# A change to a kernel

A Trainium2 kernel in raw Bass. Each change is traced through the code before it is run; then its result is given, and at the end why.

## The inputs

From the reference program:

~~~python
kernel_name = 'mk_conv_attn_hybrid_d2_conv_nhwc256_r4_748602'
~~~

The reference program's inputs, by name, type and shape:

~~~text
x: float32 [8, 16, 16, 64]
L0_conv_om_kernel: float32 [3, 3, 64, 27]
L0_conv_om_bias: float32 [27]
L0_conv_kernel: float32 [576, 64]
L0_conv_bias: float32 [1, 1, 1, 64]
L1_attn_ln_gamma: float32 [64]
L1_attn_ln_beta: float32 [64]
L1_attn_f_in_proj_w: float32 [256, 64]
L1_attn_f_conv_w: float32 [128, 1, 4]
L1_attn_f_conv_b: float32 [128]
L1_attn_f_x_proj_w: float32 [48, 128]
L1_attn_f_dt_proj_w: float32 [128, 16]
L1_attn_f_dt_proj_b: float32 [128]
L1_attn_f_A_log: float32 [128, 16]
L1_attn_f_D: float32 [128]
L1_attn_f_out_proj_w: float32 [64, 128]
L1_attn_b_in_proj_w: float32 [256, 64]
L1_attn_b_conv_w: float32 [128, 1, 4]
L1_attn_b_conv_b: float32 [128]
L1_attn_b_x_proj_w: float32 [48, 128]
L1_attn_b_dt_proj_w: float32 [128, 16]
L1_attn_b_dt_proj_b: float32 [128]
L1_attn_b_A_log: float32 [128, 16]
L1_attn_b_D: float32 [128]
L1_attn_b_out_proj_w: float32 [64, 128]
L1_ffn_W_gat: float32 [64, 16]
L1_ffn_att_src: float32 [4, 4]
L1_ffn_att_dst: float32 [4, 4]
L1_ffn_b_gat: float32 [16]
L1_ffn_ln_gamma: float32 [16]
L1_ffn_ln_beta: float32 [16]
L1_ffn_W1: float32 [4, 64, 128]
L1_ffn_b1: float32 [4, 128]
L1_ffn_W2: float32 [4, 128, 64]
L1_ffn_b2: float32 [4, 64]
L1_ffn_edge_index: int32 [2, 262144]
~~~

## The kernel

This version passes the check below. Parts that the changes do not touch are left out, as marked.

~~~python
from contextlib import ExitStack
import concourse.bass as bass
from concourse import mybir
P = 128
BATCH, HEIGHT, WIDTH, C = 8, 16, 16, 64
SEQ = HEIGHT * WIDTH
T = BATCH * SEQ
NT = T // P
K2 = 9
OM = 3 * K2
OMW = 32
DI, DS, DTR, TAPS = 128, 16, 16, 4
SEQP = SEQ + 2 * (TAPS - 1)
HALF = T // 2
EDGES = 262144
EPP = EDGES // P
LAST = T - 1
HI, LO = 32, 64
HALVED, QUARTER, TOP = EPP // 2, EPP // 4, 16
# ... lines 20 to 23 left out
CHUNKS = [(e, HCH) for e in range(0, LIST, HCH)]
SRC_BITS = 14
OWNER0 = P // 2
KEY0 = 1 << 24
NO_KEY = -float(1 << 26)
CAP = 56
W = 56
ROUNDS = CAP // 8
OMQ = 4
TPQ = NT // OMQ
DVE_TAPS = [5, 4] + [3] * (NT - 2)
NPO = T // P
W_AT = (0, 14, 28, 42, W)
WCH = len(W_AT) - 1
COUNT_AT, BASE_AT, TABLE_AT = (4, 7), 9, 13
HATS_AT = (2, 5, 8)
WC_MAX = max(b - a for a, b in zip(W_AT, W_AT[1:]))
POOL_NODES = 5
EARLY, MIDDLE = 2, 5
HEADS, EXP = 4, 4
HE = HEADS * EXP
ROW = HE + HEADS
FOLD = C + ROW
JB = 6
J_BANK = ((0, 6, 2), (6, 12, 3), (12, 16, 0))
J_GROUP = [0] * 6 + [1] * 6 + [2] * 4
WMAMBA = 2 * 8 * 16
# ... lines 51 to 56 stand in the diff
LEFT_COLUMN = 9 + (P // LW) * 33
LEFT_ROUND = 4 + 8 * LEFT_COLUMN
F32 = mybir.dt.float32
BF16 = mybir.dt.bfloat16
I32 = mybir.dt.int32
ALU = mybir.AluOpType
ACT = mybir.ActivationFunctionType
AX = mybir.AxisListType.X
class Link:
    def __init__(self, eng, sem):
        self.eng, self.sem, self.n = eng, sem, 0
    def __call__(self, ins):
        self.go(ins)
        self.wait()
    def go(self, ins):
        self.n += 1
        ins.then_inc(self.sem, 1)
    def wait(self):
        self.eng.wait_ge(self.sem, self.n)
def program(nc, a, out):
    with ExitStack() as ctx:
        def sb(name, shape, dt=F32):
            return ctx.enter_context(nc.sbuf_tensor(name, shape, dt))
        def sem(name):
            return ctx.enter_context(nc.semaphore(name))
        ps = ctx.enter_context(nc.psum_tensor("ps", [P, 8, 512], F32))
        def banks(lo, n, parts=P):
            return ps[0:parts, lo:lo + n, :].rearrange("p b n -> p (b n)")
        class Arena:
            def __init__(self, name, words):
                self.mem, self.words, self.top = sb(name, [P, words]), words, 0
            def __call__(self, n, dt=F32, parts=P):
                lo, words = self.top, n if dt != BF16 else (n + 1) // 2
                self.top += words
                assert self.top <= self.words, self.top
                v = self.mem[0:parts, lo:lo + words]
# ... lines 93 to 119 left out
        neg_a = [sb(f"neg_a{d}", [P, DS]) for d in range(2)]
# ... lines 121 to 191 left out
        ar = Arena("arena", 26800)
        one_hi = ar(HI * HCH, BF16).rearrange("p (v e) -> p v e", v=HI)
        one_lo = ar(LO * HCH, BF16).rearrange("p (v e) -> p v e", v=LO)
        s_buf = [ar(K2 * SEQ).rearrange("p (k y x) -> p k y x", k=K2, x=WIDTH)]
# ... lines 196 to 198 left out
        wy_end = ar.top
        ar.top = 0
# ... lines 201 to 204 left out
        first, second = ar(HALVED), ar(HALVED)
        x_dup = ar(NT * 2 * C).rearrange("p (t r c) -> p t r c", t=NT, r=2)
        assert ar.top <= (HI + LO) * HCH // 2
        ar.top = 0
        third, fourth = ar(QUARTER), ar(QUARTER)
        code, code_src, code_lo, code_hi = (ar(LIST, I32) for _ in range(4))
        counted = ar(LIST)
        ar.top = 0
        own1 = ar(CAP * P, BF16).rearrange("p (c q) -> p c q", c=CAP)
        look = ar(CAP * P, BF16).rearrange("p (c q) -> p c q", c=CAP)
        pay = ar(CAP * 2 * W, BF16).rearrange("p (c h w) -> p c h w", c=CAP, h=2)
        slot1 = ar(CAP * W, BF16).rearrange("p (c w) -> p c w", c=CAP)
        key_tmp = ar(KEYS + CAP, BF16)
        assert ar.top <= (HI + LO) * HCH // 2
        ar.top = wy_end
        cw_b = [ar(TAPS * DI).rearrange("p (k c) -> p k c", k=TAPS) for _ in range(2)]
        om_t = s_t[1].rearrange("p n q -> p (n q)")[:, 0:TPQ * P]
        ar.top = 0
        xnt = ar(BATCH * SEQP).rearrange("p (b s) -> p b s", b=BATCH)
        x0_at = ar.top
        xs, zs, dtv, uu = ([ar(T)] for _ in range(4))
        bc3 = [ar(T, BF16) for _ in range(2)]
        wg_t = xs[0][0:HE, 0:2 * C]
        loop_at = ar.top
        da = [ar(HALF) for _ in range(2)]
        hh = [ar(HALF) for _ in range(2)]
        gg = [ar(HALF) for _ in range(2)]
        x1_at = ar.top
        for x in (xs, zs, dtv, uu):
            x.append(ar(T))
        ar.top = loop_at
        sp_ln = [ar(T)]
        sp_c = [ar(T)]
        r1 = ar(T, parts=64)
        state_rows = ar.mem[C:C + 2 * DS, ar.top - T:ar.top]
        ar.top = 0
        vt = ar(T // 2)
        v_tok, d_tok = (ar(NT * C).rearrange("p (t c) -> p t c", t=NT) for _ in range(2))
        hid = [ar(HID * 8) for _ in range(2)]
        assert ar.top <= x0_at + 2 * T
        ar.top = x0_at + 2 * T
        a_e, b_e = (ar(HEADS * NPO * W).rearrange("p (h j w) -> p h j w", h=HEADS, j=NPO) for _ in range(2))
        eo = ar(NPO // 2 * EXP * C).rearrange("p (j e c) -> p j e c", j=NPO // 2, e=EXP)
        assert ar.top <= x1_at
        diff_t = b_e.rearrange("p h j w -> p (h j w)")[:, 0:T // 2]
        left_p = b_e.rearrange("p h j w -> p (h j w)")[:, 0:EXP * NPO * LW].rearrange("p (x j w) -> p x j w", x=EXP, j=NPO)
        ar.top = x1_at
        left_w = ar(HEADS * NPO * LW).rearrange("p (h j w) -> p h j w", h=HEADS, j=NPO)
        assert ar.top <= x1_at + T
        e_c = left_w.rearrange("p h j w -> p (h j w)")
        def chunk_products(wc):
            return prod[:, 0:HE * NPO * wc].rearrange("p (h x j w) -> p h x j w", h=HEADS, x=EXP, j=NPO)
        def chunk_exp(wc):
            return banks(2, 2)[:, 0:HEADS * NPO * wc].rearrange("p (h j w) -> p h j w", h=HEADS, j=NPO)
        def chunk_rows(wc):
            return nb_t[:, 0:ROW * wc].rearrange("p (r w) -> p r w", r=ROW)
        def chunk_weights(wc):
            return e_c[:, 0:HEADS * NPO * wc].rearrange("p (h j w) -> p h j w", h=HEADS, j=NPO)
        ar.top = x1_at + T
        prod = ar(HE * NPO * WC_MAX)
        ar.top = x1_at + 2 * T
        left_all = ar(P * (ROW + 1)).rearrange("p (e r) -> p e r", e=P)
        lk = ar(2 * P, I32).rearrange("p (a e) -> p a e", a=2)
        lkf = ar(2 * P).rearrange("p (a e) -> p a e", a=2)
# ... lines 269 to 272 left out
        xc = br(T, parts=C).rearrange("p (b q) -> p b q", b=BATCH)
        wx = br(NT * K2 * WIDTH).rearrange("p (t k x) -> p t k x", t=NT, k=K2)
        xn2 = wx.rearrange("p t k x -> p (t k x)")[:, 0:NT * 2 * C].rearrange("p (t r c) -> p t r c", t=NT, r=2)
        s2_at = br.top
        s_buf.append(br(K2 * SEQ).rearrange("p (k y x) -> p k y x", k=K2, x=WIDTH))
        s_rows = [b.rearrange("p k y x -> p k (y x)") for b in s_buf]
        br.top = 0
        own_end = CAP * P // 2
        br.top = s2_at - 512
        sp_ln.append(br(T))
        sp_c.append(br(T))
        assert br.top <= br.words
        br.top = 0
        cs = [br(HALF) for _ in range(2)]
        bx = br(HALF)
        assert br.top <= own_end
        br.top = 0
        b2_rest = br(EXP * C, parts=64)
        b2_part = br(EXP * C, BF16, parts=96)
        br.top = own_end
        resb = br(NPO * C).rearrange("p (j c) -> p j c", j=NPO)
        nb = br(W * ROW).rearrange("p (w r) -> p w r", w=W)
        res_t = nb.rearrange("p w r -> p (w r)")[:, 0:NPO // 2 * P].rearrange("p (a q) -> p a q", q=P)
        cs.append(br(NPO * C))
        t2 = cs[2].rearrange("p (j c) -> p j c", j=NPO)
        cs.append(sb("cs3", [P, HALF])[:])
        nb_t = br(ROW * WC_MAX)
        res_d = nc.dram_tensor("res_scratch", [T, C], F32).ap()
        tab_d = nc.dram_tensor("node_rows", [T, ROW], F32).ap()
        cnt_d = nc.dram_tensor("hist_scratch", [4, T], F32).ap()
        row_d = nc.dram_tensor("state_rows", [2, 2 * DS, T], F32).ap()
        left_d = nc.dram_tensor("left_scratch", [1, P * (ROW + 1)], F32).ap()
        names = """x_in xb_ready edge_in wconv_in gb_in wmamba_in cw_in wffn_in att_in pool_step xdup_in ident_ready const_ready dve_step act_step
            xt_ready stats_ready pair_ready var_ready std_ready gn_ready xhat_ready xhat2_ready xc_ready
            ompad_ready omt_psum omt_ready om_ready om_read off_ready abs_step wx_ready
            hat_ready s_ready s2_ready st_psum st_ready xk_psum xk_ready conv_out t1_ready
            onehot_ready onehot_used hist_ready hist_out hist_back
            ln_var ln_std res_ready res_out res_back xn_ready xn2_ready xnt_psum xnt_ready taps_ready
            xs_psum xs_ready z_psum z_ready dbc_psum hi_ready rest_ready mid_ready bc_ready dt_psum
            dtw_psum dtw_ready sp_relu sp_abs sp_exp sp_ln dt_ready uu_ready nega_ready diag_ready
            own_ready base_psum base_read pay_ready ell_psum idx_ready left_psum left_count left_known
            ell_read look_read rows_kept rows_out c_in0 c_in1 c_in2 c_in3 bx_in b_psum b_made bx_ready bx_put da_ready scan_ready last_ready g_ready g_used da_zero yg_ready
            fold_in fold_const fold_psum fold_ready rest_t_psum rest_t_ready b2_ready t2_psum stats2 t2_ready v_ready vt_psum vt_ready h_psum h_ready tab_out last_in nb_in0 nb_in1 nb_in2 nb_in3 e_in exp_ready
            hid_psum hid_ready eo_psum eo_read gate_ready
            left_step pause_step left_idx_ready left_row_in left_out left_in left_e left_exp late_ready out_ready out2_ready out_done""".split()
        s = {n: sem(n) for n in names}
        block = ctx.enter_context(nc.Block())
        PRE = ("f_", "b_")
        edge_v = a["edges"].rearrange("r (p e) -> r p e", p=P)
        @block.sync
        def _(sp):
            x_tiles = a["x"].rearrange("(t p) c -> p t c", p=P)
            for r in range(2):
                sp.dma_start(x_dup[:, :, r, :], x_tiles).then_inc(s["xdup_in"], 16)
            om_k = a["om_kernel"].rearrange("(y x) c n -> x c y n", x=3)
            for r in range(2):
                sp.dma_start(w_om2[C * r:C * r + C, :, 0:OM], om_k[r]).then_inc(s["wconv_in"], 16)
            sp.dma_start(w_om1[:, :, 0:OM], om_k[2]).then_inc(s["wconv_in"], 16)
            sp.dma_start(b_om[:], a["om_bias"].to_broadcast([P, OM])).then_inc(s["wconv_in"], 16)
            sp.dma_start(w_cv[:], a["kernel"].rearrange("(k c) n -> c k n", c=C)).then_inc(s["wconv_in"], 16)
            sp.dma_start(b_cv[:], a["bias"].to_broadcast([P, C])).then_inc(s["wconv_in"], 16)
            sp.dma_start(src_i, edge_v[0]).then_inc(s["edge_in"], 16)
            sp.dma_start(dst_i, edge_v[1]).then_inc(s["edge_in"], 16)
            sp.dma_start(x_tok[:], x_tiles).then_inc(s["x_in"], 16)
            for d, pre in enumerate(PRE):
                sp.dma_start(cw_b[d], a[pre + "conv_w"].to_broadcast([P, TAPS * DI])
                             .rearrange("p (k c) -> p k c", k=TAPS)).then_inc(s["cw_in"], 16)
                for r in range(2):
                    sp.dma_start(in_w[d][C * r:C * r + C, :], a[pre + "in_w"]).then_inc(s["cw_in"], 16)
            for d, pre in enumerate(PRE):
                sp.dma_start(vec[d][:], a[pre + "vec"]).then_inc(s["wmamba_in"], 16)
                sp.dma_start(xd_w[d][:], a[pre + "xd_w"]).then_inc(s["wmamba_in"], 16)
                for r in range(3):
                    sp.dma_start(xp_w[d][:, 32 * r:32 * r + 32], a[pre + "xp_w"][:, DTR:DTR + 2 * DS]).then_inc(s["wmamba_in"], 16)
                sp.dma_start(dp_w[d][:], a[pre + "dp_w"]).then_inc(s["wmamba_in"], 16)
                sp.dma_start(neg_a[d][:], a[pre + "a_log"]).then_inc(s["wmamba_in"], 16)
# ... lines 349 to 356 left out
            sp.dma_start(b2[:], a["b2"].to_broadcast([96, EXP * C])).then_inc(s["wffn_in"], 16)
            sp.dma_start(att[:].rearrange("p a n -> p (a n)"), a["att"].to_broadcast([P, 2 * HE])).then_inc(s["att_in"], 16)
            sp.dma_start(rows16[:].rearrange("p a n -> p (a n)"), a["rows16"].to_broadcast([P, 3 * HE])).then_inc(s["att_in"], 16)
            sp.dma_start(att_blk, a["att_blk"]).then_inc(s["fold_in"], 16)
            for d, pre in enumerate(PRE):
                sp.dma_start(o_wt[d], a[pre + "o_wt"]).then_inc(s["fold_in"], 16)
            for g in range(NT // TPQ):
                sp.wait_ge(s["res_ready"], g + 1)
                sp.dma_start(res_d.rearrange("(t p) c -> p t c", p=P)[:, TPQ * g:TPQ * g + TPQ], x_tok[:, TPQ * g:TPQ * g + TPQ]).then_inc(s["res_out"], 16)
            sp.wait_ge(s["res_out"], 16 * (NT // TPQ))
            sp.wait_ge(s["xn_ready"], NT // TPQ)
            sp.dma_start(resb, res_d.rearrange("(p j) c -> p j c", p=P)).then_inc(s["res_back"], 16)
            sp.wait_ge(s["hist_ready"], 1)
            sp.dma_start(cnt_d.rearrange("g (h l) -> (g h) l", l=LO), hist_s[:]).then_inc(s["hist_out"], 16)
            sp.wait_ge(s["hist_out"], 16)
            sp.dma_start(cnt4[:], cnt_d.rearrange("g (p j) -> p g j", p=P)).then_inc(s["hist_back"], 16)
            def row_of(n, i0):
                d, c0 = n // (2 * DS), (n // DS) % 2 * HALF
                return row_d[d, i0:i0 + 1, c0:c0 + HALF].to_broadcast([P, HALF])
            def b_row(grp):
                if grp:
                    sp.wait_ge(s["bx_put"], grp)
                n = GROUP * grp + GROUP - 1
                sp.dma_start(bx, row_of(n, n % DS)).then_inc(s["bx_in"], 16)
            def c_row(n):
                if n >= GROUP:
                    sp.wait_ge(s["g_ready"], n - GROUP + 3)
                sp.dma_start(cs[n % GROUP], row_of(n, DS + n % DS)).then_inc(s[f"c_in{n % GROUP}"], 16)
            for d in range(2):
                sp.wait_ge(s["rows_kept"], 2 * d + 2)
                sp.dma_start(row_d[d], state_rows).then_inc(s["rows_out"], 16)
                sp.wait_ge(s["rows_out"], 16 * d + 16)
                if d == 0:
                    b_row(0)
                    for n in (0, 1, 3):
                        c_row(n)
            sp.wait_ge(s["dt_ready"], 2)
            c_row(2)
            for n in range(GROUP, STATES):
                c_row(n)
                if n % GROUP == 0:
                    b_row(n // GROUP)
            sp.wait_ge(s["h_ready"], 3)
            sp.dma_start(tab_d.rearrange("(p j) r -> p j r", p=P), hrow[:]).then_inc(s["tab_out"], 16)
            sp.wait_ge(s["tab_out"], 16)
            sp.dma_start(last[:], tab_d[LAST:T, :].to_broadcast([P, ROW])).then_inc(s["last_in"], 16)
            out_v = out.rearrange("(p j) c -> p j c", p=P)
            sp.wait_ge(s["late_ready"], 1)
            sp.dma_start(out_v[:, NPO // 2:NPO], t2[:, NPO // 2:NPO]).then_inc(s["out_done"], 16)
            sp.wait_ge(s["out2_ready"], 1)
            sp.dma_start(out_v[:, 0:POOL_NODES], t2[:, 0:POOL_NODES]).then_inc(s["out_done"], 16)
            sp.wait_ge(s["out_ready"], 1)
            sp.dma_start(out_v[:, POOL_NODES:NPO // 2], t2[:, POOL_NODES:NPO // 2]).then_inc(s["out_done"], 16)
            sp.wait_ge(s["out_done"], 48)
        @block.gpsimd
        def _(g):
            k = Link(g, s["pool_step"])
            k(g.memset(ident[:], 0.0))
            k(g.affine_select(out=ident[:], in_=ident[:], compare_op=ALU.not_equal, fill=1.0, base=0,
                              pattern=[[-1, P]], channel_multiplier=1))
# ... lines 417 to 460 left out
            for i in range(NT):
                if i % TPQ == 0:
                    g.wait_ge(s["wx_ready"], i // TPQ + 1)
                if i >= 2:
                    g.wait_ge(s["st_psum"], 3 * i - 3)
                kk, nk = slice(DVE_TAPS[i], K2), K2 - DVE_TAPS[i]
                g.tensor_tensor(s_buf[i % 2][:, kk], wy[:, i, kk].unsqueeze(3).to_broadcast([P, nk, HEIGHT, WIDTH]),
                                wx[:, i, kk].unsqueeze(2).to_broadcast([P, nk, HEIGHT, WIDTH]), ALU.mult).then_inc(s["s2_ready"], 1)
                if i == 3:
                    g.wait_ge(s["const_ready"], 1)
                    g.wait_ge(s["cw_in"], 96)
                    tap_weights(0)
                elif i == 5:
                    tap_weights(1)
                elif i == 7:
                    g.wait_ge(s["wmamba_in"], WMAMBA)
                    for d in range(2):
                        g.tensor_tensor(diag_d[d][:], ident[:], vec[d][:, 2:3].to_broadcast([P, P]), ALU.mult).then_inc(s["diag_ready"], 1)
                        g.wait_ge(s["diag_ready"], d + 1)
            def own_b(grp):
                d, c0 = grp // (2 * GROUP), grp // GROUP % 2 * HALF
                g.wait_ge(s["bx_in"], 16 * grp + 16)
                g.tensor_tensor(bx, uu[d][:, c0:c0 + HALF], bx, ALU.mult).then_inc(s["bx_ready"], 1)
            def with_c(n):
                g.wait_ge(s["scan_ready"], n + 3)
                g.wait_ge(s[f"c_in{n % GROUP}"], 16 * (n // GROUP) + 16)
# ... lines 487 to 492 stand in the diff
                g.tensor_tensor(uu[d], dtv[d], xs[d], ALU.mult).then_inc(s["uu_ready"], 1)
                if d == 0:
                    g.wait_ge(s["uu_ready"], 1)
                    own_b(0)
            g.wait_ge(s["bc_ready"], 2)
            g.wait_ge(s["uu_ready"], 2)
            g.wait_ge(s["rows_out"], 32)
            for n in range(STATES - 1):
                with_c(n)
                if n % GROUP == GROUP - 1:
                    own_b(n // GROUP + 1)
            g.sem_inc(s["pause_step"], 1)
            g.wait_ge(s["left_known"], 1)
            rounds = g.value_load(nleft_i[0:1, 0:1], min_val=0, max_val=EPP)
            with g.If(rounds > 0):
                g.wait_ge(s["tab_out"], 16)
                with g.Fori(0, rounds) as r:
                    with g.Fori(0, 8) as c:
                        n = r * 8 + c
                        g.wait_ge(s["left_idx_ready"], n + 1)
                        g.wait_ge(s["pause_step"], n * 3 + 1)
                        g.tensor_tensor(pause[:, 0:1], pause[:, 2:3], pause[:, 2:3], ALU.add).then_inc(s["pause_step"], 1)
                        g.indirect_dma_start(out=left_row[:, 0:ROW], out_offset=None, in_=tab_d,
                                             in_offset=bass.IndirectOffsetOnAxis(ap=left_idx[:, 0:1], axis=0)).then_inc(s["left_row_in"], 16)
                        g.wait_ge(s["left_row_in"], n * 16 + 16)
                        g.wait_ge(s["pause_step"], n * 3 + 2)
# ... lines 519 to 539 left out
        def _(pe):
# ... lines 541 to 651 left out
                if i in COUNT_AT:
                    hist_chunk(COUNT_AT.index(i))
                elif i == BASE_AT:
                    owners_before()
                elif i == TABLE_AT:
                    slot_table()
            conv_tail(NT - 1)
            pe.wait_ge(s["left_count"], 1)
            pe.wait_ge(s["ell_read"], 1)
            pe.transpose(ps[0:1, 4, 3 * P:4 * P], nleft[:, 0:1], ident[:]).then_inc(s["left_psum"], 1)
            for i in range(NT):
                if i == NT - TPQ:
                    stream(LN_STREAM, 3)
                if i in (0, NT - TPQ):
                    pe.wait_ge(s["xn2_ready"], 1 + (i > 0))
                m = pe.transpose(ps[:, i // 4, (i % 4) * P:(i % 4) * P + P], xn2[:, i].rearrange("p r c -> p (r c)"), ident[:])
                if i in (NT - TPQ - 1, NT - 1):
                    m.then_inc(s["xnt_psum"], 1)
            pe.wait_ge(s["fold_ready"], 7)
            pe.wait_ge(s["wmamba_in"], WMAMBA)
            for d in range(2):
                pe.matmul(ps[:, 7, DI * d:DI * d + DI], xd_w[d][:], dp_w[d][:], start=True, stop=True).then_inc(s["dtw_psum"], 1)
            stream(COPY_STREAM, 5)
            pe.wait_ge(s["xnt_ready"], 4)
            pe.wait_ge(s["taps_ready"], 4)
            def project_x(d):
                for hf in range(2):
                    if d:
                        pe.wait_ge(s["rest_ready"], hf + 1)
                    for q in (2 * hf, 2 * hf + 1):
                        for j in range(TAPS // 2):
                            shift = 2 * j if d == 0 else TAPS + 1 - 2 * j
                            m = pe.matmul(ps[:, 4 * d + q, :], w_tap[d][:, j, :], xnt[:, 2 * q:2 * q + 2, shift:shift + SEQ],
                                          start=(j == 0), stop=(j == TAPS // 2 - 1))
                    m.then_inc(s["xs_psum"], 1)
                    if d == 0 and hf == 0:
                        pe.wait_ge(s["res_back"], 16)
                        pe.wait_ge(s["left_known"], 1)
                        for a2 in range(NPO // 2):
                            m = pe.transpose(ps[:, 4 + a2 // 4, P * (a2 % 4):P * (a2 % 4) + P],
                                             resb[:, 2 * a2:2 * a2 + 2, :].rearrange("p j c -> p (j c)"), ident[:])
                        m.then_inc(s["rest_t_psum"], 1)
            def project_z(d):
# ... lines 695 to 700 stand in the diff
                    for q in (2 * hf, 2 * hf + 1):
                        m = pe.matmul(ps[:, 4 * d + q, :], in_w[d][0:C, DI:2 * DI], xnt[0:C, 2 * q:2 * q + 2, TAPS - 1:TAPS - 1 + SEQ],
                                      start=True, stop=True)
                    m.then_inc(s["z_psum"], 1)
            def project_bc_dt(d):
                for hf in range(2):
                    pe.wait_ge(s["xs_ready"], 2 * d + hf + 1)
                    if d:
                        pe.wait_ge(s["sp_abs"], hf + 1)
                        pe.wait_ge(s["sp_relu"], hf + 1)
                    else:
                        pe.wait_ge(s["rest_t_ready"], 1)
                    for q in (2 * hf, 2 * hf + 1):
                        m = pe.matmul(ps[0:96, 4 - 4 * d + q, :], xp_w[d][:], xs[d][:, 512 * q:512 * q + 512], start=True, stop=True)
                    m.then_inc(s["dbc_psum"], 1)
                for hf in range(2):
                    for q in (2 * hf, 2 * hf + 1):
                        m = pe.matmul(ps[:, 4 * d + q, :], dt_w[d][:], xs[d][:, 512 * q:512 * q + 512], start=True, stop=True)
                    m.then_inc(s["dt_psum"], 1)
            project_x(0)
            pe.wait_ge(s["dtw_ready"], 2)
            project_bc_dt(0)
            project_x(1)
            project_bc_dt(1)
            project_z(0)
            project_z(1)
            def rows(n):
                d, hf = n // (2 * DS), n // DS % 2
                pe.wait_ge(s["scan_ready"], n + 1)
                for q in range(2):
                    m = pe.matmul(ps[:, 6 * (n % 2) + q, :], sel[:, n % DS:n % DS + 1].to_broadcast([96, P]),
                                  bc3[d][0:96, hf * HALF + 512 * q:hf * HALF + 512 * q + 512], start=True, stop=True)
                m.then_inc(s["b_psum"], 1)
            def add_state(n):
                if n == STATES - 1:
                    pe.wait_ge(s["last_ready"], 1)
                else:
                    pe.wait_ge(s["g_ready"], n + 3)
                for q in range(2):
                    m = pe.matmul(ps[:, 4 + q, :], ident[:], gg[n % 2][:, 512 * q:512 * q + 512], start=False, stop=True, skip_group_check=True)
                m.then_inc(s["g_used"], 1)
# ... lines 742 to 752 left out
            def out_forward(j):
                pe.matmul(token_out(j), zs[0][:, j:T:NPO], o_w[0][:], start=False, stop=True, skip_group_check=True)
# ... lines 755 to 768 left out
            for n in range(STATES):
                blk, i = n // DS, n % DS
                if n == 2 * DS:
# ... lines 772 to 776 left out
                elif i == 3 and blk:
                    pe.wait_ge(s["yg_ready"], blk)
# ... lines 779 to 788 left out
            add_state(STATES - 3)
            pe.wait_ge(s["scan_ready"], STATES + 1)
# ... lines 791 to 794 left out
            add_state(STATES - 2)
            add_state(STATES - 1)
            for j in range(early, NPO):
                out_backward(j, 0)
            pe.wait_ge(s["yg_ready"], 4)
# ... lines 800 to 842 left out
        def _(act):
# ... lines 844 to 849 left out
            for b in range(BATCH):
                f(xpad[C:P, b, 1:1 + HEIGHT, 0:WIDTH], ps[C:P, b // 2, (b % 2) * SEQ:(b % 2) * SEQ + SEQ].rearrange("p (y x) -> p y x", x=WIDTH),
                  ACT.Identity, scale=gnv[C:P, 1, b:b + 1], bias=gnv[C:P, 2, b:b + 1]).then_inc(s["xhat2_ready"], 1)
            act.wait_ge(s["xhat_ready"], BATCH)
            f(xc.rearrange("p b (y x) -> p b y x", x=WIDTH), xpad[0:C, :, 1:1 + HEIGHT, 1:1 + WIDTH], ACT.Copy).then_inc(s["xc_ready"], 1)
            f(pause[:, 3:4], ident[:, 0:1], ACT.Sigmoid)
            act.wait_ge(s["omt_psum"], 1)
            f(om_t, ps[:, 4, :], ACT.Copy).then_inc(s["omt_ready"], 1)
            def hats(q):
# ... lines 859 to 863 left out
                f(wx[:, ii], wx[:, ii], ACT.Relu, scale=-1.0, bias=1.0)
                act.wait_ge(s["abs_step"], 2 * q + 2)
                f(wy[:, ii], wy[:, ii], ACT.Relu, scale=-1.0, bias=1.0)
                f(msk[:, ii], om[:, ii, 2 * K2:OM], ACT.Sigmoid).then_inc(s["hat_ready"], 1)
            def xk_copy(n):
# ... lines 869 to 872 left out
                f(xk[b % 2][:, tau, 288 * hf:288 * hf + 288], ps[:, 7, 0:288], ACT.Copy).then_inc(s["xk_ready"], 1)
# ... lines 874 to 881 left out
            for i in range(NT):
                if i >= 2:
                    act.wait_ge(s["conv_out"], i - 1)
                for q in range(3):
                    n = 3 * i + q
                    act.wait_ge(s["st_psum"], n + 1)
                    f(s_t[i % 2][:, 6 * q:6 * q + 6, :].rearrange("p n q -> p (n q)"), banks(2 * (n % 2), 2)[:, 0:6 * P], ACT.Copy).then_inc(s["st_ready"], 1)
# ... lines 889 to 892 left out
                if i == NT - 2:
                    act.wait_ge(s["fold_psum"], 2)
                    f(wg_t, ps[0:HE, 7, 0:2 * C], ACT.Copy).then_inc(s["fold_ready"], 1)
                    for r in range(2):
                        rr, at = slice(C * r, C * r + C), FOLD * r + C
                        f(fold[rr, at:at + HE], ps[rr, 7, 192:192 + HE], ACT.Copy).then_inc(s["fold_ready"], 1)
# ... lines 899 to 902 left out
                if i == NT - 2:
                    act.wait_ge(s["fold_psum"], 3)
                    for r in range(2):
                        rr, at = slice(C * r, C * r + C), FOLD * r + C + HE
                        f(fold[rr, at:at + HEADS], ps[rr, 7, 192 + HE:192 + ROW], ACT.Copy).then_inc(s["fold_ready"], 1)
                elif i == NT - 1:
                    act.wait_ge(s["fold_psum"], 5)
                    for d in range(2):
                        f(o_w[d][:, C:FOLD], ps[:, 7, 256 + 32 * d:256 + 32 * d + ROW], ACT.Copy).then_inc(s["fold_ready"], 1)
            ln_root(5)
            act.wait_ge(s["s_ready"], NT)
            act.wait_ge(s["s2_ready"], NT)
            for part in range(2):
                sl = slice(0, NT - TPQ) if part == 0 else slice(NT - TPQ, NT)
                act.wait_ge(s["xn_ready"], 3 + part)
                f(xn2[:, sl, 0, :], x_tok[:, sl], ACT.Copy)
                f(xn2[:, sl, 1, :], x_tok[:, sl], ACT.Copy).then_inc(s["xn2_ready"], 1)
                if part == 0:
                    ln_root(6)
                    ln_root(7)
            act.wait_ge(s["gb_in"], 32)
            act.wait_ge(s["da_zero"], 1)
            for part in range(2):
                act.wait_ge(s["xnt_psum"], part + 1)
                bb = slice(0, 6) if part == 0 else slice(6, 8)
                for r in range(2):
                    rr = slice(C * r, C * r + C)
                    f(xnt[rr, bb, TAPS - 1 - r:TAPS - 1 - r + SEQ], ps[rr, 3 * part:3 + part, :].rearrange("p b n -> p (b n)").rearrange("p (b s) -> p b s", s=SEQ),
# ... lines 931 to 941 stand in the diff
            def silu_z(d):
                for hf in range(2):
                    act.wait_ge(s["z_psum"], 2 * d + hf + 1)
                    f(zs[d][:, cols[hf]], banks(4 * d + 2 * hf, 2), ACT.Silu).then_inc(s["z_ready"], 1)
            for d in range(2):
                for hf in range(2):
                    act.wait_ge(s["xs_psum"], 2 * d + hf + 1)
                    f(xs[d][:, cols[hf]], banks(4 * d + 2 * hf, 2), ACT.Silu, bias=vec[d][:, 0:1]).then_inc(s["xs_ready"], 1)
                    if d == 0 and hf == 0:
                        act.wait_ge(s["look_read"], 1)
                        act.wait_ge(s["rest_t_psum"], 1)
                        f(res_t.rearrange("p a q -> p (a q)"), banks(4, 2), ACT.Copy).then_inc(s["rest_t_ready"], 1)
# ... lines 954 to 980 stand in the diff
            f(pause[:, 3:4], ident[:, 0:1], ACT.Sqrt)
            act.wait_ge(s["ln_var"], 9)
            f(lns[:, 4, :], lns[:, 3, :], ACT.Sqrt).then_inc(s["ln_std"], 1)
            for q in range(2):
                act.wait_ge(s["vt_psum"], q + 1)
                f(vt[:, 512 * q:512 * q + 512], ps[:, 6 + q, :], ACT.Copy).then_inc(s["vt_ready"], 1)
            def hidden(n):
                h, e = n // EXP, n % EXP
                act.wait_ge(s["hid_psum"], n + 1)
                if n >= 2:
                    act.wait_ge(s["eo_psum"], n - 1)
                f(hid[n % 2], banks(6, 2), ACT.Gelu, bias=b1[:, e:e + 1]).then_inc(s["hid_ready"], 1)
                if e == 0 and h:
                    experts_read()
            def experts_read():
                act.wait_ge(s["eo_psum"], EXP)
                for hf in range(2):
                    j0 = 4 * hf
                    f(eo[:, j0:j0 + 4].rearrange("p j e c -> p (j e c)"), banks(4 * hf, 2), ACT.Copy).then_inc(s["eo_read"], 1)
            for n in range(EARLY):
                hidden(n)
            act.wait_ge(s["e_in"], 1)
            f(g1[:], g1[:], ACT.Exp).then_inc(s["exp_ready"], 1)
            f(g2[:], g2[:], ACT.Exp).then_inc(s["exp_ready"], 1)
            rounds = act.value_load(nleft_i[0:1, 0:1], min_val=0, max_val=EPP)
            with act.If(rounds > 0):
                with act.Fori(0, rounds) as r:
                    with act.Fori(0, 8 * (P // LW)) as c:
                        n = r * (8 * (P // LW)) + c
                        act.wait_ge(s["left_e"], n + 1)
                        f(g1[:], g1[:], ACT.Exp).then_inc(s["left_exp"], 1)
                        f(left_w, left_w, ACT.Exp).then_inc(s["left_exp"], 1)
            for n in range(EARLY, MIDDLE):
                hidden(n)
            for c in range(WCH):
                act.wait_ge(s["e_in"], c + 2)
                f(g1[:], g1[:], ACT.Exp).then_inc(s["exp_ready"], 1)
                e_w = chunk_weights(W_AT[c + 1] - W_AT[c])
                f(chunk_exp(W_AT[c + 1] - W_AT[c]), e_w, ACT.Exp).then_inc(s["exp_ready"], 1)
# ... lines 1020 to 1024 left out
            f(gate[:], gate[:], ACT.Exp).then_inc(s["ln_std"], 1)
        @block.vector
        def _(v):
# ... lines 1028 to 1033 left out
            v.sem_inc(s["g_ready"], 2)
            v.sem_inc(s["g_used"], 2)
            v.sem_inc(s["scan_ready"], 2)
            v.memset(pause[:], 0.0)
            for b in range(BATCH):
                if b % 2 == 0:
                    v.wait_ge(s["xt_ready"], b // 2 + 1)
                k.go(v.bn_stats(out=st6[:, b, :], in_=ps[:, b // 2, (b % 2) * SEQ:(b % 2) * SEQ + SEQ]))
# ... lines 1042 to 1057 left out
            for b in range(BATCH):
                ts(xpad[0:C, b, 1:1 + HEIGHT, 1:1 + WIDTH], ps[0:C, b // 2, (b % 2) * SEQ:(b % 2) * SEQ + SEQ].rearrange("p (y x) -> p y x", x=WIDTH),
# ... lines 1060 to 1081 left out
            fold_keys(first, second, edge, HALVED)
            sift(first, second, keys[:, 0:HALVED], HALVED // 2)
# ... lines 1084 to 1103 left out
            def second_fold():
                upper = listed[:, 0:QUARTER]
                fold_keys(upper, third, first, QUARTER)
# ... lines 1107 to 1211 left out
            def slots():
# ... lines 1213 to 1215 left out
                v.sem_inc(s["look_read"], 1)
# ... lines 1217 to 1225 left out
            def slot_list():
                v.wait_ge(s["ell_psum"], 1)
                v.tensor_copy(ell[:].rearrange("p h w -> p (h w)"), ps[:, 4, 2 * P:2 * P + 2 * W]).then_inc(s["ell_read"], 1)
                v.wait_ge(s["ell_read"], 1)
# ... lines 1230 to 1298 left out
            v.wait_ge(s["xb_ready"], 1)
            for i in range(2, NT):
                ahead(i)
                taps(i)
                if i >= 4:
                    conv_sum(i - 4)
                behind(i)
            conv_sum(NT - 4)
            ln_second(2)
            conv_sum(NT - 3)
            slot_list()
            for r in range(2):
                rr = slice(C * r, C * r + C)
                k(v.memset(xnt[rr, :, 0:TAPS - 1 - r], 0.0))
                m = v.memset(xnt[rr, :, TAPS - 1 - r + SEQ:SEQP], 0.0)
                if r:
                    m.then_inc(s["da_zero"], 1)
                else:
                    k(m)
            conv_sum(NT - 2)
            ln_end(2)
            conv_sum(NT - 1)
            ln_first(3)
            ln_second(3)
            ln_end(3)
            left_rounds()
            def rests(d):
# ... lines 1326 to 1334 stand in the diff
            def softplus_low(d):
                v.wait_ge(s["sp_exp"], d + 1)
                k(ts(sp_c[d], uu[d], 1.0, 1.0, ALU.add, ALU.subtract))
                k(tt(sp_c[d], uu[d], sp_c[d], ALU.subtract))
            def softplus_sum(d):
                v.wait_ge(s["sp_ln"], d + 1)
# ... lines 1341 to 1349 stand in the diff
                cols = slice(HALF * hf, HALF * hf + HALF)
                v.wait_ge(s["sp_abs"], 2 + hf + 1)
# ... lines 1352 to 1361 stand in the diff
                if n % GROUP < GROUP - 1:
                    made = grp * (GROUP - 1) + n % GROUP + 1
                    v.wait_ge(s["b_psum"], made)
                    tt(b, uu[d][:, c0:c0 + HALF], b, ALU.mult).then_inc(s["b_made"], 1)
                v.wait_ge(s["da_ready"], n + 1)
                v.wait_ge(s["g_ready"], n + 1)
                if n % GROUP < GROUP - 1:
                    v.wait_ge(s["b_made"], made)
                else:
                    v.wait_ge(s["bx_put"], grp + 1)
                o, x0, x1 = hh[e], da[e], b
                if d:
                    o, x0, x1 = o[:, ::-1], x0[:, ::-1], x1[:, ::-1]
                v.tensor_tensor_scan(o, x0, x1, 0.0, ALU.mult, ALU.add).then_inc(s["scan_ready"], 1)
            def gated(blk):
                d, c0 = blk // 2, (blk % 2) * HALF
                v.wait_ge(s["g_used"], 16 * blk + 18)
# ... lines 1379 to 1385 stand in the diff
                    v.wait_ge(s["scan_ready"], n + 2)
                    no_decay(1)
                scan_state(n)
                if n % DS == 1 and n > DS:
                    gated(n // DS - 1)
            v.wait_ge(s["scan_ready"], STATES + 2)
            v.wait_ge(s["c_in3"], 16 * (STATES // GROUP))
            v.wait_ge(s["g_used"], STATES)
            tt(gg[1], hh[1], cs[GROUP - 1], ALU.mult).then_inc(s["last_ready"], 1)
            gated(3)
            v.wait_ge(s["wffn_in"], 96)
            k(v.tensor_copy(b2_part, b2[:]))
            k(tt(b2_rest, b2[0:64, :], b2_part[0:64, :], ALU.subtract))
            k(v.tensor_copy(b2_part[0:64, :], b2_rest))
            tt(b2_part[0:32, :], b2_rest[0:32, :], b2_part[0:32, :], ALU.subtract).then_inc(s["b2_ready"], 1)
            def tokens(grp):
                j0, j1, bank = J_BANK[grp]
                return ps[:, bank, 0:FOLD * (j1 - j0)].rearrange("p (j n) -> p j n", n=FOLD)
            for grp, (j0, j1, bank) in enumerate(J_BANK):
                v.wait_ge(s["t2_psum"], grp + 1)
                for j in range(j0, j1):
                    v.bn_stats(out=st16[:, j, :], in_=tokens(grp)[:, j - j0, 0:C]).then_inc(s["stats2"], 1)
                v.wait_ge(s["stats2"], j1)
                for j in range(j0, j1):
                    k.go(v.bn_aggr(out=mv16[:, j, :], in_=st16[:, j, :]))
            k.wait()
# ... lines 1412 to 1585 left out
def laid_out(x, **w):
# ... lines 1587 to 1589 left out
    r = {
        "x": c(x).reshape(T, C), "om_kernel": c(w["L0_conv_om_kernel"]).reshape(K2, C, OM),
# ... lines 1592 to 1597 left out
        "w1": c(w["L1_ffn_W1"]), "b1": c(np.asarray(w["L1_ffn_b1"]).T), "w2": c(w["L1_ffn_W2"]),
# ... lines 1599 to 1603 left out
    for p in ("f_", "b_"):
        def m(n):
            return np.asarray(w["L1_attn_" + p + n])
        r[p + "in_w"] = c(m("in_proj_w").T)
        r[p + "conv_w"] = c(m("conv_w")[:, 0, :].T).reshape(1, TAPS * DI)
        r[p + "vec"] = c(np.stack([m("conv_b"), m("dt_proj_b"), m("D")], 1))
        r[p + "xp_w"] = c(m("x_proj_w").T)
        r[p + "xd_w"] = c(m("x_proj_w")[0:DTR])
        r[p + "dp_w"] = c(m("dt_proj_w").T)
        r[p + "a_log"] = c(m("A_log"))
        r[p + "o_w"] = c(m("out_proj_w").T)
        r[p + "o_wt"] = c(m("out_proj_w"))
    return r
def kernel(**inputs):
# ... lines 1618 to 1623 left out
    out = nc.dram_tensor("out", [T, C], F32, kind="ExternalOutput").ap()
# ... lines 1625 to 1627 left out
~~~

## The check

Each version is built for the chip and then run in the instruction-level simulator with its race detector on. The run must end, and the outputs must be finite and agree with the reference within bounds. A version can fail by a data race, a semaphore race, a deadlock, NaN or inf, wrong values, a read of memory that it has not written, or a refusal by the build. The simulator fills memory that was never written with NaN and refuses most reads of bytes that still belong to an earlier tile. The race detector takes semaphore waits and drains, with what follows from them, as order. Queue order serves between TensorE's matmuls and transposes, except in the row-tile case below; on another engine it does not order a compute instruction's write after an earlier compute instruction's read, whatever the distance. It also counts as data races, when nothing orders them, two engines on one PSUM bank and 32-partition quadrant, reads included; two matmuls from different row tiles of one tiling mode into one bank and quadrant; and two Pool instructions in which different Q7 cores both read or both write the same 16 partitions, the cores being counted from each operand's start partition. A wait on an engine's compute instruction covers its earlier compute instructions. Most reads of SBUF or PSUM bytes last written under another tensor's name are refused, padding included.

## Change 1, to the kernel above

~~~diff
--- before.py
+++ after.py
@@ -51,6 +51,7 @@
 HID = 2 * C
 LW = 32
 BIG = 1.0e30
+EXP_LN_TABLE = "natural_log_exp_and_others"
 GROUP = 4
 STATES = 4 * DS
 XK_STREAM, LN_STREAM, COPY_STREAM, Z_STREAM, STATS_STREAM = (24, 20), 26, 10, 12, 14
@@ -487,6 +488,8 @@
                 g.wait_ge(s["g_used"], n + 1)
                 g.tensor_tensor(gg[n % 2], hh[n % 2], cs[n % GROUP], ALU.mult).then_inc(s["g_ready"], 1)
             for d in range(2):
+                if d:
+                    g.wait_ge(s["dt_ready"], 2)
                 g.wait_ge(s["mid_ready"], d + 1)
                 g.tensor_tensor(bc3[d][0:32, :], r1[0:32, :], bc3[d][0:32, :], ALU.subtract).then_inc(s["bc_ready"], 1)
                 g.wait_ge(s["dt_ready"], d + 1)
@@ -695,6 +698,7 @@
                 for hf in range(2):
                     if d == 0:
                         pe.wait_ge(s["rest_ready"], 2 + hf + 1)
+                        pe.wait_ge(s["rows_kept"], 2 + hf + 1)
                     else:
                         pe.wait_ge(s["sp_abs"], 2 + hf + 1)
                         pe.wait_ge(s["sp_relu"], 2 + hf + 1)
@@ -931,11 +935,6 @@
                       ACT.Identity, scale=gb[rr, 0:1], bias=gb[rr, 1:2]).then_inc(s["xnt_ready"], 1)
             act.wait_ge(s["wmamba_in"], WMAMBA)
             for d in range(2):
-                f(neg_a[d][:], neg_a[d][:], ACT.Exp).then_inc(s["nega_ready"], 1)
-            for d in range(2):
-                act.wait_ge(s["nega_ready"], d + 1)
-                f(neg_a[d][:], neg_a[d][:], ACT.Copy, scale=-1.0).then_inc(s["nega_ready"], 1)
-            for d in range(2):
                 act.wait_ge(s["dtw_psum"], 2)
                 f(dt_w[d][:], ps[:, 7, DI * d:DI * d + DI], ACT.Copy).then_inc(s["dtw_ready"], 1)
             cols = [slice(HALF * hf, HALF * hf + HALF) for hf in range(2)]
@@ -954,27 +953,41 @@
                 for hf in range(2):
                     act.wait_ge(s["dbc_psum"], 2 * d + hf + 1)
                     f(bc3[d][0:96, cols[hf]], banks(4 - 4 * d + 2 * hf, 2, 96), ACT.Copy).then_inc(s["hi_ready"], 1)
+                    if d:
+                        act.wait_ge(s["rows_out"], 16)
+                        f(state_rows[:, cols[hf]], banks(2 * hf, 2, 96)[C:96], ACT.Copy).then_inc(s["rows_kept"], 1)
                 for hf in range(2):
                     act.wait_ge(s["dt_psum"], 2 * d + hf + 1)
                     if d == 0:
                         f(dtv[d][:, cols[hf]], banks(2 * hf, 2), ACT.Relu, bias=vec[d][:, 1:2]).then_inc(s["sp_relu"], 1)
                     f(uu[d][:, cols[hf]], banks(4 * d + 2 * hf, 2), ACT.Abs, bias=vec[d][:, 1:2]).then_inc(s["sp_abs"], 1)
+                act.preload_act_table_set(EXP_LN_TABLE)
                 act.wait_ge(s["sp_abs"], 2 * d + 2)
                 f(uu[d], uu[d], ACT.Exp, scale=-1.0).then_inc(s["sp_exp"], 1)
+                f(neg_a[d][:], neg_a[d][:], ACT.Exp).then_inc(s["nega_ready"], 1)
                 act.wait_ge(s["sp_exp"], d + 1)
                 f(sp_ln[d], uu[d], ACT.Ln, bias=1.0).then_inc(s["sp_ln"], 1)
-            silu_z(0)
-            silu_z(1)
-            act.wait_ge(s["nega_ready"], 4)
-            for n in range(STATES):
+                act.wait_ge(s["nega_ready"], 2 * d + 1)
+                f(neg_a[d][:], neg_a[d][:], ACT.Copy, scale=-1.0).then_inc(s["nega_ready"], 1)
+            def decay(n):
                 d, c0, lo = n // (2 * DS), n // DS % 2 * HALF, 1 - n // (2 * DS)
-                if n % (2 * DS) == 0:
-                    act.wait_ge(s["dt_ready"], d + 1)
-                    act.wait_ge(s["da_zero"], 2 + d)
                 act.wait_ge(s["scan_ready"], n + 1)
                 f(da[n % 2].rearrange("p (b s) -> p b s", s=SEQ)[:, :, lo:lo + SEQ - 1],
                   dtv[d][:, c0:c0 + HALF].rearrange("p (b s) -> p b s", s=SEQ)[:, :, lo:lo + SEQ - 1], ACT.Exp,
                   scale=neg_a[d][:, n % DS:n % DS + 1]).then_inc(s["da_ready"], 1)
+            act.wait_ge(s["nega_ready"], 4)
+            act.wait_ge(s["dt_ready"], 1)
+            act.wait_ge(s["da_zero"], 2)
+            decay(0)
+            decay(1)
+            silu_z(0)
+            silu_z(1)
+            for n in range(STATES):
+                if n == 2 * DS:
+                    act.wait_ge(s["dt_ready"], 2)
+                    act.wait_ge(s["da_zero"], 3)
+                if n >= 2:
+                    decay(n)
                 if n % GROUP == GROUP - 1:
                     act.wait_ge(s["bx_ready"], n // GROUP + 1)
                     f(banks(6, 2), bx, ACT.Copy).then_inc(s["bx_put"], 1)
@@ -1326,9 +1339,8 @@
                 for hf in range(2):
                     cols = slice(HALF * hf, HALF * hf + HALF)
                     v.wait_ge(s["hi_ready"], 2 * d + hf + 1)
-                    if d and hf == 0:
-                        v.wait_ge(s["rows_out"], 16)
-                    v.tensor_copy(state_rows[:, cols], ps[C:C + 2 * DS, 4 - 4 * d + 2 * hf:6 - 4 * d + 2 * hf, :].rearrange("p b n -> p (b n)")).then_inc(s["rows_kept"], 1)
+                    if d == 0:
+                        v.tensor_copy(state_rows[:, cols], banks(4 + 2 * hf, 2, 96)[C:96]).then_inc(s["rows_kept"], 1)
                     tt(r1[:, cols], banks(4 - 4 * d + 2 * hf, 2, 64), bc3[d][0:64, cols], ALU.subtract).then_inc(s["rest_ready"], 1)
                 v.wait_ge(s["rest_ready"], 2 * d + 2)
                 v.tensor_copy(bc3[d][0:64, :], r1).then_inc(s["mid_ready"], 1)
@@ -1341,9 +1353,15 @@
                 k(tt(sp_c[d], sp_c[d], sp_ln[d], ALU.add))
                 v.wait_ge(s["sp_relu"], 2 * d + 2)
                 tt(dtv[d], dtv[d], sp_c[d], ALU.add).then_inc(s["dt_ready"], 1)
+            def no_decay(d):
+                first = 0 if d == 0 else SEQ - 1
+                k(v.memset(da[0].rearrange("p (b s) -> p b s", s=SEQ)[:, :, first:first + 1], 0.0))
+                v.memset(da[1].rearrange("p (b s) -> p b s", s=SEQ)[:, :, first:first + 1], 0.0).then_inc(s["da_zero"], 1)
             rests(0)
             softplus_low(0)
             softplus_sum(0)
+            v.wait_ge(s["dt_ready"], 1)
+            no_decay(0)
             v.wait_ge(s["bc_ready"], 1)
             rests(1)
             for hf in range(2):
@@ -1352,10 +1370,6 @@
                 ts(dtv[1][:, cols], banks(4 + 2 * hf, 2), vec[1][:, 1:2], 0.0, ALU.add, ALU.max).then_inc(s["sp_relu"], 1)
             softplus_low(1)
             softplus_sum(1)
-            def no_decay(d):
-                first = 0 if d == 0 else SEQ - 1
-                k(v.memset(da[0].rearrange("p (b s) -> p b s", s=SEQ)[:, :, first:first + 1], 0.0))
-                v.memset(da[1].rearrange("p (b s) -> p b s", s=SEQ)[:, :, first:first + 1], 0.0).then_inc(s["da_zero"], 1)
             def scan_state(n):
                 d, c0, grp, e = n // (2 * DS), n // DS % 2 * HALF, n // GROUP, n % 2
                 b = banks(6 * e, 2)
@@ -1379,7 +1393,6 @@
                 tt(zs[d][:, c0:c0 + HALF], zs[d][:, c0:c0 + HALF], banks(4, 2), ALU.mult).then_inc(s["yg_ready"], 1)
             v.wait_ge(s["dt_ready"], 2)
             v.wait_ge(s["uu_ready"], 1)
-            no_decay(0)
             for n in range(STATES):
                 if n == 2 * DS:
                     v.wait_ge(s["uu_ready"], 2)
~~~

### Trace

1. The diff, hunk by hunk:
   - A string constant `EXP_LN_TABLE`.
   - Pool: for d=1, a wait on `dt_ready` >= 2 before the `bc3` subtraction.
   - PE: `project_z(0)` also waits on `rows_kept` 3 and 4 (banks 0-3).
   - ACT: `neg_a` Exp and Copy move into the `d` loop (`nega_ready`).
   - ACT: for d=1 it copies PSUM partitions 64-95 to `state_rows` (`rows_out`, `rows_kept`), and an activation table is preloaded.
   - ACT: `decay(0)` and `decay(1)` go before `silu_z`.
   - DVE: the `state_rows` copy stays only for d=0; `no_decay(0)` moves to just after `softplus_sum(0)` (`da`, `da_zero`); its definition moves up.

2. Constant and preload. `act.preload_act_table_set(EXP_LN_TABLE)` precedes Exp, Exp, Ln and Copy. The Trainium skill's ScalarE page lists `natural_log_exp_and_others` as holding exp and ln, with copy a filler in every set. The call writes no kernel buffer. Whether the builder's method takes a string is not printed.

3. Pool wait. Could `dt_ready` = 2 depend on the second `bc_ready`? The second `dt_ready` comes from `softplus_sum(1)` on DVE. That needs `sp_ln` 2, `sp_relu` 4 and `sp_exp` 2. Those need `sp_abs` 4, which needs `dt_psum` 4, which needs PE's `project_bc_dt(1)`. PE there waits on `xs_ready`, `sp_abs` 1-2 and `sp_relu` 1-2. DVE's only printed wait before that is `bc_ready` 1, which Pool supplies in trip d=0. Pool's `own_b(0)` needs `bx_in` 16, which sync issues after `rows_out` 16. No cycle: Pool merely runs later.

4. The d=1 `state_rows` copy, values. `rows_kept` gets 1 and 2 from DVE in `rests(0)`, then 3 and 4 from ACT. Could an ACT increment meet sync's wait for 2? ACT first passes `act.wait_ge(s["rows_out"], 16)`; that DMA is issued after `sp.wait_ge(s["rows_kept"], 2)`. So ACT's increments fall after that wait. Sync's second wait is for 4, both ACT copies. The second DMA's increments start only then, after ACT's waits for 16, so `rows_out` is ordered too.

5. Same copy, memory. `ar.top` after `r1` is `loop_at + 3T`, so `state_rows` is partitions 64-95 of the `gg` columns, and `r1` is partitions 0-63 of the same columns. The first DMA reads `state_rows` before ACT overwrites it: `rows_out` 16 orders this, and DVE's earlier writes with it. DVE's `r1` writes of d=1 touch other partitions. Pool's first write of `gg[0]` follows `g.wait_ge(s["rows_out"], 32)`, so the second DMA has read everything.

6. Same copy, PSUM. For d=1, hf=0 ACT reads banks 0,1, partitions 64-95, after `hi_ready` 3 has freed DVE to read `banks(0, 2, 64)`. Do the two engines collide? DVE covers quadrants 0 and 1, ACT quadrant 2. The PSUM page says that different quadrants of one bank may be accessed at once. hf=1 is the same on banks 2,3. For d=0 DVE's slice `banks(4 + 2 * hf, 2, 96)[C:96]` is the old region. The data exist: the dbc matmul writes `ps[0:96, ...]`.

7. Who overwrites banks 0-3 next? `project_z(0)`, hf=0 into banks 0,1 and hf=1 into 2,3. It waits on `rest_ready` 3 or 4 for DVE's read, and on `rows_kept` 3 or 4 for ACT's. Without the new wait ACT's read would be unordered; with it, it is closed. Deadlock through it? ACT needs `rows_out` 16, from DVE's `rests(0)` and sync, neither of which needs z.

8. `neg_a`. Trip d=0: Exp takes `nega_ready` to 1, the wait is for 1, Copy makes 2. Trip d=1: Exp makes 3, the wait is for 3, Copy makes 4. All increments are ACT's own. `act.wait_ge(s["nega_ready"], 4)` stands before `decay(0)`. The load is covered by the `WMAMBA` wait above.

9. Early `no_decay(0)`. `da[0]` and `da[1]` share bytes with `sp_ln[0]` (both at `loop_at`, 2 x HALF = T). Is `sp_ln[0]` still needed? ACT wrote it before `sp_ln` 1, which DVE waited on; DVE's last read is the sum inside `k(...)`, which waits, and `dt_ready` 1 comes after. `sp_ln[1]` lies in `br`. So columns 0 of each batch are zeroed after the last use. `sp_c[0]` is on `hh`, not `da`.

10. `decay(0)`, `decay(1)`. They wait on `dt_ready` 1 and `da_zero` 2 (1 from the `xnt` memset, 2 from `no_decay(0)`), and `scan_ready` 1 and 2 are met by `v.sem_inc(s["scan_ready"], 2)`. They write columns 1..255 of each batch. ACT's old `sp_ln[0]` write is ordered through `dt_ready`. `dtv[0]` is final. The scan reads the memset column after `da_ready`, which follows `da_zero` 2, so that same-engine read is semaphore-ordered.

11. Loop trips. n=2: `decay(2)` waits `scan_ready` 3, so scan 0 has read `da[0]`. n=3: `decay(3)` waits 4, so scan 1 has read banks 6,7 before ACT puts `bx` there; that still precedes `bx_put`. n=32: waits `dt_ready` 2 and `da_zero` 3; DVE's `no_decay(1)` waits `scan_ready` 34, scan 31 done, which needs only `da_ready` 32. n=63 waits 64.

12. `silu_z` used to precede every decay. Did a reader of `zs` rely on `da_ready`? `gated(0)` on DVE prints only a `g_used` 18 wait before touching `zs[0]`. It runs after `scan_state(17)`, where DVE waited for `da_ready` 18. `decay(2)` onward follow both `silu_z` calls on ACT, so `da_ready` >= 3 covers them: the order survives.

13. Does PE overwrite z banks before `silu_z` reads them? `rows(0)` targets banks 0,1 and its printed wait on `scan_ready` 1 is met at the start; the guarding lines are left out. No printed dependency of `rows(0)` passes through a decay, so moving two decays does not loosen it. `silu_z` needs `z_psum`, which needs `rows_kept` 4 and `sp_relu` 4, all available before DVE's scans. ACT does not wait on a scan in between.

14. Weighing: the riskiest new access is ACT's read of banks 0-3 at partitions 64-95, beside DVE and ahead of `project_z(0)`; the quadrant split and `pe.wait_ge(s["rows_kept"], 2 + hf + 1)` close it. The early zeroing on `sp_ln[0]` bytes is closed by `dt_ready` 1. The forecast is a pass, with residual doubt in the preload call and the left-out PE lines.

Verdict before the run: it passes the check (chance of passing: 86 in 100).

### Result

The version passed the check. It also gave the right result on a Trainium2 chip.

## Why change 1 passed

A near version was refused by the build:

~~~text
AssertionError: assertion failed: matches!(in_space, MemoryType::SB | MemoryType::DRAM)
  line 1633, in kernel: program(nc, a, out)
  line 322, in program: @block.sync
  line 387, in _: sp.dma_start(row_d[d], banks(4 - 4 * d, 4, 2 * DS)).then_inc(s["rows_out"], 16)
~~~

From that version to this one (the hunks that bear on the fault; 2 others are left out):

~~~diff
--- before.py
+++ after.py
@@ -238,4 +238,5 @@
         sp_c = [ar(T)]
         r1 = ar(T, parts=64)
+        state_rows = ar.mem[C:C + 2 * DS, ar.top - T:ar.top]
         ar.top = 0
         vt = ar(T // 2)
@@ -384,6 +385,6 @@
                 sp.dma_start(cs[n % GROUP], row_of(n, DS + n % DS)).then_inc(s[f"c_in{n % GROUP}"], 16)
             for d in range(2):
-                sp.wait_ge(s["dbc_psum"], 2 * d + 2)
-                sp.dma_start(row_d[d], banks(4 - 4 * d, 4, 2 * DS)).then_inc(s["rows_out"], 16)
+                sp.wait_ge(s["rows_kept"], 2 * d + 2)
+                sp.dma_start(row_d[d], state_rows).then_inc(s["rows_out"], 16)
                 sp.wait_ge(s["rows_out"], 16 * d + 16)
                 if d == 0:
@@ -699,5 +699,5 @@
                     if d == 0:
                         pe.wait_ge(s["rest_ready"], 2 + hf + 1)
-                        pe.wait_ge(s["rows_out"], 32)
+                        pe.wait_ge(s["rows_kept"], 2 + hf + 1)
                     else:
                         pe.wait_ge(s["sp_abs"], 2 + hf + 1)
@@ -954,4 +954,7 @@
                     act.wait_ge(s["dbc_psum"], 2 * d + hf + 1)
                     f(bc3[d][0:96, cols[hf]], banks(4 - 4 * d + 2 * hf, 2, 96), ACT.Copy).then_inc(s["hi_ready"], 1)
+                    if d:
+                        act.wait_ge(s["rows_out"], 16)
+                        f(state_rows[:, cols[hf]], banks(2 * hf, 2, 96)[C:96], ACT.Copy).then_inc(s["rows_kept"], 1)
                 for hf in range(2):
                     act.wait_ge(s["dt_psum"], 2 * d + hf + 1)
@@ -1337,4 +1340,6 @@
                     cols = slice(HALF * hf, HALF * hf + HALF)
                     v.wait_ge(s["hi_ready"], 2 * d + hf + 1)
+                    if d == 0:
+                        v.tensor_copy(state_rows[:, cols], banks(4 + 2 * hf, 2, 96)[C:96]).then_inc(s["rows_kept"], 1)
                     tt(r1[:, cols], banks(4 - 4 * d + 2 * hf, 2, 64), bc3[d][0:64, cols], ALU.subtract).then_inc(s["rest_ready"], 1)
                 v.wait_ge(s["rest_ready"], 2 * d + 2)
~~~

The place most easily broken is the way the B and C rows leave PSUM for `row_d`. The DMA must read SBUF, and the staging bytes must be free when ACT takes over the second copy.

The rule is the build's: its assertion allows only `MemoryType::SB | MemoryType::DRAM`. The PSUM page says the same, that DMA cannot touch PSUM. The near version issued `sp.dma_start(row_d[d], banks(4 - 4 * d, 4, 2 * DS))`, whose source is a slice of `ps`, and the message names that line. Here sync issues `sp.dma_start(row_d[d], state_rows)`, a view of the SBUF arena. DVE fills it for d=0, and ACT for d=1 by `f(state_rows[:, cols[hf]], banks(2 * hf, 2, 96)[C:96], ACT.Copy)`.

The rest holds by three lines. `act.wait_ge(s["rows_out"], 16)` keeps ACT from overwriting rows that the first DMA still reads. `sp.wait_ge(s["rows_kept"], 2 * d + 2)` holds each DMA until its two copies are done. `pe.wait_ge(s["rows_kept"], 2 + hf + 1)` keeps `project_z(0)` off banks 0-3 until ACT has read them. ACT reads partitions 64-95 while DVE reads 0-63, so the two stay in different quadrants.

The near version's waits on `dbc_psum` were not run, since its build stopped first.

The trace in hindsight. The forecast was right. Steps 4 to 7 decided it: the `rows_kept` and `rows_out` counts, the quadrant split and PE's added wait all recount correctly.

Step 3 is false in "DVE's only printed wait before that is `bc_ready` 1": `rests(1)` also waits on `hi_ready` 3 and 4; `bc_ready` 1 is the only one that Pool supplies.

Step 11 is false in "which needs only `da_ready` 32": scan 31 also waits on `g_ready` 32 and `bx_put` 8. ACT issues that eighth `bx_put` in trip 31, before its waits in trip 32, so no cycle forms.

The result settles the doubt about `preload_act_table_set`. Step 13 rested on left-out PE lines.

To carry over. When a change moves a PSUM evacuation between engines, check that the DMA still reads an SBUF copy, that the staging bytes are released by the earlier DMA's semaphore, and that the next matmul into those banks waits for the new reader.
